# A change to a kernel

A Trainium2 kernel in raw Bass. Each change is traced through the code before it is run; then its result is given, and at the end why.

## The inputs

From the reference program:

~~~python
kernel_name = 'mk_cond_seq_d2_seqx_r8_49dce4'
~~~

The reference program's inputs, by name, type and shape:

~~~text
x: float32 [32, 32, 128]
cond_2048: float32 [32, 256]
mask_BxS_ik0: int32 [32, 32]
L0_cond_ln_g: float32 [128]
L0_cond_ln_b: float32 [128]
L0_cond_ada_w: float32 [384, 256]
L0_cond_ada_b: float32 [384]
L0_cond_in_proj_w: float32 [512, 128]
L0_cond_conv_w: float32 [256, 4]
L0_cond_conv_b: float32 [256]
L0_cond_x_proj_w: float32 [96, 256]
L0_cond_dt_proj_w: float32 [256, 64]
L0_cond_dt_proj_b: float32 [256]
L0_cond_A_log: float32 [256, 16]
L0_cond_D_param: float32 [256]
L0_cond_out_proj_w: float32 [128, 256]
L1_cond_norm_scale: float32 [128]
L1_cond_norm_bias: float32 [128]
L1_cond_Wq: float32 [128, 128]
L1_cond_bq: float32 [128]
L1_cond_Wk: float32 [128, 128]
L1_cond_bk: float32 [128]
L1_cond_Wv: float32 [128, 128]
L1_cond_bv: float32 [128]
L1_cond_film_emb_W: float32 [256, 256]
L1_cond_film_emb_b: float32 [256]
L1_cond_film_norm_scale: float32 [128]
L1_cond_film_norm_bias: float32 [128]
L1_cond_film_out_W: float32 [128, 128]
L1_cond_film_out_b: float32 [128]
~~~

## The kernel

This version passes the check below. Parts that the changes do not touch are left out, as marked.

~~~python
import concourse.bass as bass
from concourse import mybir
from contextlib import ExitStack
B, S, D = 32, 32, 128
DI, N, R, CONV = 256, 16, 64, 4
HEAD = 8
E = 256
EPS = 1e-5
P = 128
HALVES = DI // P
CHUNKS = 2
CB_ = B // CHUNKS
CT = CB_ * S
TILES = CT // P
TB = P // S
KC = E // P
PARTS = 3
BCR = 2 * N
MASKED = -1e30
PACK_ADA = [("cond", KC * B), ("ada_w", KC * 3 * D), ("ada_b", 3), ("ln_g", 1), ("ln_b", 1)]
PACK_SSM = [("ident", P), ("in_w", 2 * DI), ("conv_w", HALVES * CONV), ("conv_b", HALVES), ("xp_dt", HALVES * R),
            ("xp_bc", HALVES * PARTS * BCR), ("dt_w", DI), ("dt_b", HALVES), ("a_log", HALVES * N),
            ("d_skip", HALVES), ("sel_seed", BCR)]
PACK_ATT = [("out_w", HALVES * D), ("norm_s", 1), ("norm_b", 1), ("wq", D), ("wk", D), ("wv", D),
            ("film_w", KC * 2 * D), ("film_b", 2), ("fnorm_s", 1), ("fnorm_b", 1), ("fo_w", D), ("heads", D)]
def columns(pack):
    at, out = 0, {}
    for name, width in pack:
        out[name] = (at, at + width)
        at += width
    return out, at
def mamba_attention_kernel(nc, x, pack_ada, pack_ssm, pack_att, rows, key_rows, mask_row, mask_tok, film_ob, out):
    fp32, bf16, i32 = mybir.dt.float32, mybir.dt.bfloat16, mybir.dt.int32
    ALU, ACT, AX = mybir.AluOpType, mybir.ActivationFunctionType, mybir.AxisListType
    with ExitStack() as ctx:
        def sb(name, shape, dt=fp32):
            return ctx.enter_context(nc.sbuf_tensor(name, shape, dt))
        def pb(name, shape):
            return ctx.enter_context(nc.psum_tensor(name, shape, fp32))
        def sem(name):
            return ctx.enter_context(nc.semaphore(name))
        x_sb = sb("x_sb", [P, CHUNKS * TILES, D])
        at_ada, n_ada = columns(PACK_ADA)
        at_ssm, n_ssm = columns(PACK_SSM)
# ... lines 45 to 54 left out
        def ada(name):
            return ada_sb[:, at_ada[name][0]:at_ada[name][1]]
        def ssm(name):
            return ssm_sb[:, at_ssm[name][0]:at_ssm[name][1]]
        def att(name):
            return att_sb[:, at_att[name][0]:at_att[name][1]]
# ... lines 61 to 71 left out
        d_skip = ssm("d_skip")
        sel_seed = ssm("sel_seed")[0:PARTS * BCR, :]
        out_w = att("out_w").rearrange("p (h e) -> p h e", h=HALVES)
        film_w = att("film_w").rearrange("p (k e) -> p k e", k=KC)
# ... lines 76 to 88 left out
        a_neg = sb("a_neg", [P, HALVES * N])
        sel = sb("sel", [PARTS * BCR, BCR, P], bf16)
        diag_d = sb("diag_d", [P, HALVES, P])
        valid = sb("valid", [P, CHUNKS * TILES])
        half_neg = sb("half_neg", [P, TILES])
        def per_chunk(name, shape, dt=fp32):
            return [sb(f"{name}{c}", shape, dt) for c in range(CHUNKS)]
        def shared(name, shape, dt=fp32):
            return [sb(name, shape, dt)] * CHUNKS
        def norm_buffers(name):
            return {"stats": shared(name + "_stats", [P, TILES, 6]), "mv": shared(name + "_mv", [P, TILES, 2]),
                    "var": shared(name + "_var", [P, TILES]), "rstd": shared(name + "_rstd", [P, TILES]),
                    "hat": shared(name + "_hat", [P, TILES, D])}
        ln0, ln1, ln2 = norm_buffers("ln0"), norm_buffers("ln1"), norm_buffers("ln2")
        xn = shared("xn", [P, CT])
        u = per_chunk("u", [P, HALVES, CT])
        z_s = per_chunk("z_s", [P, HALVES, CT])
        bc_parts = per_chunk("bc_parts", [PARTS * BCR, CT], bf16)
        bc_rest = shared("bc_rest", [PARTS * BCR, CT])
        dt_r = shared("dt_r", [R, CT])
        sp = shared("sp", [P, HALVES, CT])
        dt = per_chunk("dt", [P, HALVES, CT])
        dtu = per_chunk("dtu", [P, HALVES, CT])
        g = shared("g", [P, HALVES, CT])
        x1 = shared("x1", [P, TILES, D])
        x1b = shared("x1b", [P, TILES, D])
        x1n = shared("x1n", [P, CT])
# ... lines 116 to 129 left out
        gate_x = kv[:, 0:2, :, :].rearrange("p t j e -> p (t j e)")
        y1 = shared("y1", [P, TILES, D])
        fh = [xn[0], sb("fh1", [P, CT])]
        res = per_chunk("res", [P, TILES, D])
        RD, RB, RH, RC = 4, 5, 3, 3
        EARLY = 1
        LEAD = 2
# ... lines 137 to 146 left out
        att_banks = [
            {"proj": w0, "x1T": w1, "k": w2, "q": w0, "v": w1, "qT": w0, "kT": w2, "kv": (w1, w2, w0, w1), "y1": w2,
             "yT": w0, "out": y_ps[0]},
            {"proj": w2, "x1T": w1, "k": c_ps[0], "q": c_ps[1], "v": b_ps, "qT": w2, "kT": y_ps[0],
             "kv": (y_ps[1], w0, w1, c_ps[0]), "y1": c_ps[1], "yT": b_ps, "out": w2},
        ]
        bc_banks = [c_ps[0], w0]
# ... lines 154 to 156 left out
        names = """cleared const_gp cond_ready ada_mm ada_biased ln_tmp_ready ln_affine gate_spread gate_mm gate_ready mask_neg film_mm
            film_biased film_affine a_exp_ready a_ready mask_ready
            stat0 aggr0 var0 rstd0 hat0 hat0_T xg_ready xn_ready x_mm z_mm conv_first conv_tap u_ready z_ready
            bc_mm bc_top bc_rest_ready bc_mid bc_ready dtr_mm dtr_ready dt_mm sp_abs sp_relu sp_exp_ready sp_ready dt_ready
            dtu_ready b_mm b_copied drive_ready drive_early decay_ready scan_done c_mm hc_ready y_mm
            g_ready proj_mm gated_ready x1_ready x1b_ready stat1 aggr1 var1 rstd1 hat1 hat1_T x1n_ready
            k_mm k_max_ready k_sub_ready k_exp_ready k_sum_ready k_den_ready k_inv_ready k_soft_ready
            q_mm q_max_ready q_sub_ready q_exp_ready q_sum_ready q_inv_ready v_mm v_ready
# ... lines 165 to 167 left out
        def batches(ap):
            return ap.rearrange("p (b t) -> p b t", t=S)
        def over_steps(ap):
            return ap.unsqueeze(2).broadcast_to([P, CB_, S])
        def over_head(ap):
            return ap.unsqueeze(2).broadcast_to([P, TILES * D // HEAD, HEAD])
        def in_heads(ap):
            return ap.rearrange("p (g e) -> p g e", e=HEAD)
        def mine(c):
            return slice(c * CB_, (c + 1) * CB_)
        def tiled(ap):
            return ap.rearrange("p (t e) -> p t e", e=D)
        def drives(i):
            return i if i > EARLY else i + 1
        block = ctx.enter_context(nc.Block())
        @block.sync
        def _(sync):
            x_v = x.rearrange("(n p) d -> p n d", p=P)
            sync.dma_start(x_sb[:, 0:TILES, :], x_v[:, 0:TILES, :]).then_inc(x_in[0], 16)
            sync.dma_start(ssm_sb[:, :], pack_ssm).then_inc(ssm_in, 16)
            sync.dma_start(x_sb[:, TILES:, :], x_v[:, TILES:, :]).then_inc(x_in[1], 16)
            sync.dma_start(mask_row_i[:, :], mask_row).then_inc(mask_in, 16)
            sync.dma_start(mask_tok_i[:, :], mask_tok).then_inc(mask_in, 16)
            out_v = out.rearrange("(n p) d -> p n d", p=P)
            for c in range(CHUNKS):
                sync.wait_ge(s["res_ready"], c + 1)
                sync.dma_start(out_v[:, c * TILES:(c + 1) * TILES, :], res[c][:, :, :]).then_inc(out_done, 16)
            sync.wait_ge(out_done, 16 * CHUNKS)
        @block.gpsimd
        def _(gp):
            tt, ts = nc.gpsimd.tensor_tensor, nc.gpsimd.tensor_scalar
            def rstd(k, buf, c):
                gp.wait_ge(s[f"var{k}"], c + 1)
                if k == 0 and c == 0:
                    gp.wait_ge(s["cleared"], 5)
                tt(buf["rstd"][c][:, :], buf["var"][c][:, :], half_neg[:, :], ALU.pow).then_inc(s[f"rstd{k}"], 1)
            def drive_step(i):
                c = i // N
                gp.wait_ge(s["b_copied"], i + 1)
                if i >= RD:
                    gp.wait_ge(s["scan_done"], i - RD + 1)
                if i == 0:
                    for h in range(HALVES):
                        gp.wait_ge(s["dtu_ready"], h + 1)
                        last = tt(drive[:, 0, h, :], dtu[0][:, h, :], b_bc[:, 0, :], ALU.mult)
                    last.then_inc(s["drive_ready"], 1)
                    return
                if i % N == 0:
                    gp.wait_ge(s["dtu_ready"], HALVES * (c + 1))
                tt(drive[:, i % RD, :, :], dtu[c][:, :, :],
                   b_bc[:, i % RB, :].unsqueeze(1).broadcast_to([P, HALVES, CT]), ALU.mult).then_inc(s["drive_ready"], 1)
            nc.gpsimd.memset(warm_in[:, :], 0.0).then_inc(s["cleared"], 1)
            nc.gpsimd.memset(half_neg[:, :], -0.5).then_inc(s["cleared"], 1)
            nc.gpsimd.memset(decay[:, :, :, :].rearrange("p r h (b t) -> p (r h b) t", t=S)[:, :, 0:1], 0.0)\
                .then_inc(s["cleared"], 1)
            nc.gpsimd.memset(key_rhs[:, :], 1.0).then_inc(s["cleared"], 1)
            nc.gpsimd.memset(k_big[:, :, :, :], 0.0).then_inc(s["cleared"], 1)
            rstd(0, ln0, 0)
            gp.wait_ge(ssm_in, 16)
            ts(sel[:, :, :], sel_seed.unsqueeze(2).broadcast_to([PARTS * BCR, BCR, P]), 1.0, 0.0, ALU.mult, ALU.add)\
                .then_inc(s["const_gp"], 1)
            for h in range(HALVES):
                ts(diag_d[:, h, :], ident, d_skip[:, h:h + 1], 0.0, ALU.mult, ALU.add).then_inc(s["const_gp"], 1)
            def late_sums(c):
                gp.wait_ge(s["x1_ready"], c + 1)
                gp.wait_ge(row_in, 48)
                tt(x1b[c][:, :, :], x1[c][:, :, :], film_ob_bc[:, :].unsqueeze(1).broadcast_to([P, TILES, D]),
                   ALU.add).then_inc(s["x1b_ready"], 1)
            def adaptive_shift(c):
                gp.wait_ge(s["xg_ready"], c + 1)
                gp.wait_ge(s["ln_affine"], 2)
                tt(batches(xn[c][:, :]), batches(xn[c][:, :]), over_steps(ln_add[:, mine(c)]), ALU.add)\
                    .then_inc(s["xn_ready"], 1)
            def film_shift(c):
                gp.wait_ge(s["fm_ready"], c + 1)
                gp.wait_ge(s["film_affine"], 3)
                tt(batches(fh[c][:, :]), batches(fh[c][:, :]), over_steps(film_add[:, mine(c)]), ALU.add)\
                    .then_inc(s["fh_ready"], 1)
            def soft_keys(c):
                gp.wait_ge(s["k_inv_ready"], c + 1)
                tt(batches(k_soft[c][:, :]), batches(k_exp[c][:, :]), over_steps(k_inv[c][:, :]), ALU.mult)\
                    .then_inc(s["k_soft_ready"], 1)
            gp.wait_ge(s["ada_biased"], 1)
            ts(gate_x.rearrange("p (b t) -> p b t", t=S), adas[:, 2, :].unsqueeze(2).broadcast_to([P, B, S]), 1.0, 0.0,
               ALU.mult, ALU.add).then_inc(s["gate_spread"], 1)
            gp.dma_start(rows_sb[:, :], rows).then_inc(row_in, 16)
            gp.dma_start(key_lhs[:, :], key_rows).then_inc(row_in, 16)
            gp.dma_start(film_ob_bc[:, :], film_ob.partition_broadcast(P)).then_inc(row_in, 16)
            gp.wait_ge(mask_in, 32)
            ts(key_rhs[0:1, :], mask_row_i[:, :], 1.0, MASKED, ALU.is_equal, ALU.mult).then_inc(s["mask_ready"], 1)
            ts(valid[:, :], mask_tok_i[:, :], 1.0, -1.0, ALU.is_equal, ALU.mult).then_inc(s["mask_neg"], 1)
            gp.wait_ge(s["mask_neg"], 1)
            ts(valid[:, :], valid[:, :], 1.0, 1.0, ALU.mult, ALU.add).then_inc(s["mask_ready"], 1)
            rstd(0, ln0, 1)
            drive_step(0)
            for i in range(CHUNKS * N):
                c, n = i // N, i % N
                if i + LEAD < CHUNKS * N:
                    drive_step(i + LEAD)
                if c == 0 and n == 0:
                    adaptive_shift(1)
                if c == 1 and n == 4:
                    rstd(1, ln1, 0)
                if c == 1 and n == 9:
                    soft_keys(0)
                if c == 1 and n == 10:
                    late_sums(0)
                if c == 1 and n == 14:
                    rstd(2, ln2, 0)
            rstd(1, ln1, 1)
            film_shift(0)
            rstd(2, ln2, 1)
            gp.wait_ge(s["res_ready"], 1)
            late_sums(1)
        @block.scalar
        def _(act):
            A = nc.scalar.activation
            act.dma_start(ada_sb[:, :], pack_ada).then_inc(ada_in, 16)
            act.dma_start(att_sb[:, :], pack_att).then_inc(att_in, 16)
            act.wait_ge(ada_in, 16)
            A(cond_s[:, :, :].rearrange("p k b -> p (k b)"), cond_in, ACT.Silu).then_inc(s["cond_ready"], 1)
            def conv_start(c):
                for h, bank in enumerate((w1, w2)):
                    act.wait_ge(s["x_mm"], HALVES * c + h + 1)
                    A(u[c][:, h, :], bank[:, :], ACT.Identity, bias=conv_b[:, h:h + 1],
                      scale=conv_w[:, h, CONV - 1:CONV]).then_inc(s["conv_first"], 1)
            def silu_u(c):
                for h in range(HALVES):
                    act.wait_ge(s["conv_tap"], HALVES * (CONV - 1) * c + HALVES * (CONV - 2) + h + 1)
                    A(u[c][:, h, :], u[c][:, h, :], ACT.Silu).then_inc(s["u_ready"], 1)
            def silu_z(c, banks):
                for h, bank in enumerate(banks):
                    act.wait_ge(s["z_mm"], HALVES * c + h + 1)
                    A(z_s[c][:, h, :], bank[:, :], ACT.Silu).then_inc(s["z_ready"], 1)
            def copy_dt_rows(c):
                act.wait_ge(s["dtr_mm"], c + 1)
                A(dt_r[c][:, :], w0[0:R, :], ACT.Copy).then_inc(s["dtr_ready"], 1)
            def top_bc(c):
                act.wait_ge(s["bc_mm"], c + 1)
                A(bc_parts[c][:, :], bc_banks[c][0:PARTS * BCR, :], ACT.Copy).then_inc(s["bc_top"], 1)
            def copy_gates():
                for c in range(CHUNKS):
                    act.wait_ge(s["gate_mm"], c + 1)
                    A(gate_tok[:, c * TILES:(c + 1) * TILES, :], tiled(c_ps[c][:, :]), ACT.Copy)\
                        .then_inc(s["gate_ready"], 1)
            def softplus(c):
                for h, bank in enumerate((w1, w2)):
                    act.wait_ge(s["dt_mm"], HALVES * c + h + 1)
                    A(sp[c][:, h, :], bank[:, :], ACT.Abs, bias=dt_b[:, h:h + 1]).then_inc(s["sp_abs"], 1)
                    if c:
                        A(dt[c][:, h, :], bank[:, :], ACT.Relu, bias=dt_b[:, h:h + 1]).then_inc(s["sp_relu"], 1)
                act.wait_ge(s["sp_abs"], HALVES * (c + 1))
            def softplus_end(c):
                for h in range(HALVES):
                    A(sp[c][:, h, :], sp[c][:, h, :], ACT.Exp, scale=-1.0).then_inc(s["sp_exp_ready"], 1)
                for h in range(HALVES):
                    act.wait_ge(s["sp_exp_ready"], HALVES * c + h + 1)
                    A(sp[c][:, h, :], sp[c][:, h, :], ACT.Ln, bias=1.0).then_inc(s["sp_ready"], 1)
            def decays(i):
                c, n = i // N, i % N
                if n == 0:
                    act.wait_ge(s["dt_ready"], HALVES * (c + 1))
                    act.wait_ge(s["a_ready"], 1)
                    act.wait_ge(s["cleared"], 3)
                if i >= RD:
                    act.wait_ge(s["scan_done"], i - RD + 1)
                for h in range(HALVES):
                    A(batches(decay[:, i % RD, h, :])[:, :, 1:S], batches(dt[c][:, h, :])[:, :, 1:S], ACT.Exp,
                      scale=a_neg[:, h * N + n:h * N + n + 1]).then_inc(s["decay_ready"], 1)
            def copy_b(i):
                act.wait_ge(s["b_mm"], i + 1)
                if i - RB == EARLY:
                    act.wait_ge(s["drive_early"], 1)
                elif i >= RB:
                    act.wait_ge(s["drive_ready"], drives(i - RB))
                A(b_bc[:, i % RB, :], b_ps[:, :], ACT.Copy).then_inc(s["b_copied"], 1)
            def x1_affine(c):
                act.wait_ge(s["hat1_T"], c + 1)
                if c == 0:
                    act.wait_ge(att_in, 16)
                A(x1n[c][:, :], att_banks[c]["x1T"][:, :], ACT.Identity, bias=att("norm_b"), scale=att("norm_s"))\
                    .then_inc(s["x1n_ready"], 1)
            def values(c):
                act.wait_ge(s["v_mm"], c + 1)
                for t in range(TILES):
                    A(v_sb[c][:, t, :], tiled(att_banks[c]["v"][:, :])[:, t, :], ACT.Copy, scale=valid[:, c * TILES + t:c * TILES + t + 1])\
                        .then_inc(s["v_ready"], 1)
            def key_exp(c):
                act.wait_ge(s["k_sub_ready"], c + 1)
                A(k_exp[c][:, :], k_exp[c][:, :], ACT.Exp).then_inc(s["k_exp_ready"], 1)
            def query_exp(c):
                act.wait_ge(s["q_sub_ready"], c + 1)
                A(q_exp[c][:, :], q_exp[c][:, :], ACT.Exp).then_inc(s["q_exp_ready"], 1)
            def copy_q(c):
                act.wait_ge(s["q_T"], c + 1)
                A(q_cm[c][:, :], att_banks[c]["qT"][:, :], ACT.Copy).then_inc(s["q_cm_ready"], 1)
            def turned(c):
                if c == 0:
                    copy_q(c)
                act.wait_ge(s["k_T"], c + 1)
                act.wait_ge(s["cleared"], 5)
                if c:
                    act.wait_ge(s["kv_mm"], TILES * c)
                for j in range(TB if c == 0 else TB // 2):
                    A(k_big[j * S:(j + 1) * S, :, j, :], tiled(att_banks[c]["kT"][j * S:(j + 1) * S, :]), ACT.Copy)\
                        .then_inc(s["k_big_ready"], 1)
            def film_silu(c):
                act.wait_ge(s["fh_ready"], c + 1)
                A(fh[c][:, :], fh[c][:, :], ACT.Silu).then_inc(s["fs_ready"], 1)
# ... lines 377 to 431 left out
        def _(dve):
            V = nc.vector
            def norm_stats(k, buf, c, src):
                if k:
                    dve.wait_ge(s[("", "x1_ready", "y1_ready")[k]], c + 1)
                for t in range(TILES):
                    V.bn_stats(buf["stats"][c][:, t, :], src(t)).then_inc(s[f"stat{k}"], 1)
                dve.wait_ge(s[f"stat{k}"], TILES * (c + 1))
                for t in range(TILES):
                    V.bn_aggr(buf["mv"][c][:, t, :], buf["stats"][c][:, t, :]).then_inc(s[f"aggr{k}"], 1)
                dve.wait_ge(s[f"aggr{k}"], TILES * (c + 1))
                V.tensor_scalar(buf["var"][c][:, :], buf["mv"][c][:, :, 1:2].rearrange("p t o -> p (t o)"), EPS, None,
                                ALU.add).then_inc(s[f"var{k}"], 1)
            def normalise(k, buf, c, src):
                dve.wait_ge(s[f"rstd{k}"], c + 1)
                for t in range(TILES):
                    V.tensor_scalar(buf["hat"][c][:, t, :], src(t), buf["mv"][c][:, t, 0:1], buf["rstd"][c][:, t:t + 1],
                                    ALU.subtract, ALU.mult).then_inc(s[f"hat{k}"], 1)
            def x_tile(c):
                return lambda t: x_sb[:, c * TILES + t, :]
            def adaptive(c):
                dve.wait_ge(s["hat0_T"], c + 1)
                V.tensor_tensor(batches(xn[c][:, :]), batches(w0[:, :]), over_steps(ln_mul[:, mine(c)]), ALU.mult)\
                    .then_inc(s["xg_ready"], 1)
                if c == 0:
                    dve.wait_ge(s["xg_ready"], c + 1)
                    V.tensor_tensor(batches(xn[c][:, :]), batches(xn[c][:, :]), over_steps(ln_add[:, mine(c)]), ALU.add)\
                        .then_inc(s["xn_ready"], 1)
            def conv_taps(c, backs=range(1, CONV)):
                for back in backs:
                    for h, bank in enumerate((w1, w2)):
                        if back == 1:
                            dve.wait_ge(s["conv_first"], HALVES * c + h + 1)
                        else:
                            dve.wait_ge(s["conv_tap"], HALVES * ((CONV - 1) * c + back - 2) + h + 1)
                        V.scalar_tensor_tensor(
                            out=batches(u[c][:, h, :])[:, :, back:S], in0=batches(bank[:, :])[:, :, 0:S - back],
                            scalar=conv_w[:, h, CONV - 1 - back:CONV - back],
                            in1=batches(u[c][:, h, :])[:, :, back:S], op0=ALU.mult, op1=ALU.add)\
                            .then_inc(s["conv_tap"], 1)
            def rest_bc(c):
                dve.wait_ge(s["bc_top"], c + 1)
                V.tensor_tensor(bc_rest[c][:, :], bc_banks[c][0:PARTS * BCR, :], bc_parts[c][:, :], ALU.subtract)\
                    .then_inc(s["bc_rest_ready"], 1)
            def split_bc(c):
                dve.wait_ge(s["bc_rest_ready"], c + 1)
                for part in range(1, PARTS):
                    r = slice(part * BCR, (part + 1) * BCR)
                    V.tensor_copy(bc_parts[c][r, :], bc_rest[c][r, :]).then_inc(s["bc_mid"], 1)
                dve.wait_ge(s["bc_mid"], 2 * (c + 1))
                V.tensor_tensor(bc_parts[c][r, :], bc_rest[c][r, :], bc_parts[c][r, :], ALU.subtract)\
                    .then_inc(s["bc_ready"], 1)
            def relu_dt(c):
                for h, bank in enumerate((w1, w2)):
                    dve.wait_ge(s["sp_abs"], HALVES * c + h + 1)
                    V.tensor_scalar(dt[c][:, h, :], bank[:, :], dt_b[:, h:h + 1], 0.0, ALU.add, ALU.max)\
                        .then_inc(s["sp_relu"], 1)
            def steps_dt(c, halves=range(HALVES)):
                dve.wait_ge(s["sp_relu"], HALVES * (c + 1))
                for h in halves:
                    dve.wait_ge(s["sp_ready"], HALVES * c + h + 1)
                    V.tensor_tensor(dt[c][:, h, :], sp[c][:, h, :], dt[c][:, h, :], ALU.add).then_inc(s["dt_ready"], 1)
            def steps_dtu(c, halves=range(HALVES)):
                dve.wait_ge(s["u_ready"], HALVES * (c + 1))
                for h in halves:
                    dve.wait_ge(s["dt_ready"], HALVES * c + h + 1)
                    V.tensor_tensor(dtu[c][:, h, :], dt[c][:, h, :], u[c][:, h, :], ALU.mult).then_inc(s["dtu_ready"], 1)
            def drive_early():
                dve.wait_ge(s["dtu_ready"], HALVES)
                dve.wait_ge(s["b_copied"], EARLY + 1)
                V.tensor_tensor(drive[:, EARLY % RD, :, :], dtu[0][:, :, :],
                                b_bc[:, EARLY % RB, :].unsqueeze(1).broadcast_to([P, HALVES, CT]), ALU.mult)\
                    .then_inc(s["drive_early"], 1)
            def scan(i):
                dve.wait_ge(s["decay_ready"], HALVES * (i + 1))
                if i == EARLY:
                    dve.wait_ge(s["drive_early"], 1)
                else:
                    dve.wait_ge(s["drive_ready"], drives(i))
                if i >= RH:
                    dve.wait_ge(s["hc_ready"], i - RH + 1)
                V.tensor_tensor_scan(state[:, i % RH, :, :].rearrange("p h t -> p (h t)"),
                                     decay[:, i % RD, :, :].rearrange("p h t -> p (h t)"),
                                     drive[:, i % RD, :, :].rearrange("p h t -> p (h t)"),
                                     0.0, ALU.mult, ALU.add).then_inc(s["scan_done"], 1)
            def weigh_last(i):
                dve.wait_ge(s["scan_done"], i + 1)
                dve.wait_ge(s["c_mm"], i + 1)
                dve.wait_ge(s["y_mm"], i - RC + 1)
                for h in range(HALVES):
                    V.tensor_tensor(hc[:, i % RC, h, :], state[:, i % RH, h, :], c_ps[i % 2][:, :], ALU.mult)\
                        .then_inc(s["hc_ready"], 1)
            def weigh(i):
                dve.wait_ge(s["scan_done"], i + 1)
                dve.wait_ge(s["c_mm"], i + 1)
                if i >= RC:
                    dve.wait_ge(s["y_mm"], i - RC + 1)
                V.tensor_tensor(hc[:, i % RC, :, :], state[:, i % RH, :, :],
                                c_ps[i % 2][:, :].unsqueeze(1).broadcast_to([P, HALVES, CT]), ALU.mult)\
                    .then_inc(s["hc_ready"], 1)
            def gate_z(c):
                dve.wait_ge(s["z_ready"], HALVES * (c + 1))
                for h in range(HALVES):
                    dve.wait_ge(s["y_mm"], N * (c + 1) + (h if c == CHUNKS - 1 else 0))
                    V.tensor_tensor(g[c][:, h, :], y_ps[h][:, :], z_s[c][:, h, :], ALU.mult).then_inc(s["g_ready"], 1)
            def residual(c):
                dve.wait_ge(s["proj_mm"], c + 1)
                dve.wait_ge(s["gate_ready"], 2)
                V.tensor_tensor(x1[c][:, :, :], tiled(att_banks[c]["proj"][:, :]), gate_tok[:, c * TILES:(c + 1) * TILES, :], ALU.mult)\
                    .then_inc(s["gated_ready"], 1)
                dve.wait_ge(s["gated_ready"], c + 1)
                V.tensor_tensor(x1[c][:, :, :], x1[c][:, :, :], x_sb[:, c * TILES:(c + 1) * TILES, :], ALU.add)\
                    .then_inc(s["x1_ready"], 1)
            def keys(c):
                dve.wait_ge(s["k_mm"], c + 1)
                V.tensor_reduce(k_max[c][:, :], batches(att_banks[c]["k"][:, :]), op=ALU.max, axis=AX.X).then_inc(s["k_max_ready"], 1)
                dve.wait_ge(s["k_max_ready"], c + 1)
                V.tensor_tensor(batches(k_exp[c][:, :]), batches(att_banks[c]["k"][:, :]), over_steps(k_max[c][:, :]), ALU.subtract)\
                    .then_inc(s["k_sub_ready"], 1)
            def queries(c):
                dve.wait_ge(s["q_mm"], c + 1)
                V.tensor_reduce(q_max[c][:, :], in_heads(att_banks[c]["q"][:, :]), op=ALU.max, axis=AX.X).then_inc(s["q_max_ready"], 1)
                dve.wait_ge(s["q_max_ready"], c + 1)
                V.tensor_tensor(in_heads(q_exp[c][:, :]), in_heads(att_banks[c]["q"][:, :]), over_head(q_max[c][:, :]), ALU.subtract)\
                    .then_inc(s["q_sub_ready"], 1)
            def key_sums(c):
                dve.wait_ge(s["k_exp_ready"], c + 1)
                V.tensor_reduce(k_sum[c][:, :], batches(k_exp[c][:, :]), op=ALU.add, axis=AX.X).then_inc(s["k_sum_ready"], 1)
                dve.wait_ge(s["k_sum_ready"], c + 1)
                V.scalar_tensor_tensor(out=k_den[c][:, :], in0=k_max[c][:, :], scalar=MASKED / 2, in1=k_sum[c][:, :],
                                       op0=ALU.is_ge, op1=ALU.mult).then_inc(s["k_den_ready"], 1)
                dve.wait_ge(s["k_den_ready"], c + 1)
                V.reciprocal(k_inv[c][:, :], k_den[c][:, :]).then_inc(s["k_inv_ready"], 1)
            def soft_keys(c):
                dve.wait_ge(s["k_inv_ready"], c + 1)
                V.tensor_tensor(batches(k_soft[c][:, :]), batches(k_exp[c][:, :]), over_steps(k_inv[c][:, :]), ALU.mult)\
                    .then_inc(s["k_soft_ready"], 1)
            def spread_keys(c, js):
                dve.wait_ge(s["k_T"], c + 1)
                dve.wait_ge(s["kv_mm"], TILES * c)
                for j in js:
                    V.tensor_copy(k_big[j * S:(j + 1) * S, :, j, :], tiled(att_banks[c]["kT"][j * S:(j + 1) * S, :]))\
                        .then_inc(s["k_big_ready"], 1)
            def query_sums(c):
                dve.wait_ge(s["q_exp_ready"], c + 1)
                V.tensor_reduce(q_sum[c][:, :], in_heads(q_exp[c][:, :]), op=ALU.add, axis=AX.X)\
                    .then_inc(s["q_sum_ready"], 1)
                dve.wait_ge(s["q_sum_ready"], c + 1)
                V.reciprocal(q_inv[c][:, :], q_sum[c][:, :]).then_inc(s["q_inv_ready"], 1)
            def head_blocks(c, tiles):
                if c:
                    dve.wait_ge(s["y1_mm"], c)
                for t in tiles:
                    bank = att_banks[c]["kv"][t]
                    dve.wait_ge(s["kv_mm"], TILES * c + t + 1)
                    V.tensor_tensor(kv[:, t, :, :], tiled(bank[:, :]), heads.unsqueeze(1).broadcast_to([P, TB, D]),
                                    ALU.mult).then_inc(s["kv_ready"], 1)
            def attended(c):
                dve.wait_ge(s["y1_mm"], c + 1)
                dve.wait_ge(s["q_inv_ready"], c + 1)
                V.tensor_tensor(in_heads(y1[c][:, :, :].rearrange("p t e -> p (t e)")), in_heads(att_banks[c]["y1"][:, :]),
                                over_head(q_inv[c][:, :]), ALU.mult).then_inc(s["y1_ready"], 1)
            def film(c):
                dve.wait_ge(s["hat2_T"], c + 1)
                V.tensor_tensor(batches(fh[c][:, :]), batches(att_banks[c]["yT"][:, :]), over_steps(film_mul[:, mine(c)]), ALU.mult)\
                    .then_inc(s["fm_ready"], 1)
                if c:
                    dve.wait_ge(s["fm_ready"], c + 1)
                    V.tensor_tensor(batches(fh[c][:, :]), batches(fh[c][:, :]), over_steps(film_add[:, mine(c)]), ALU.add)\
                        .then_inc(s["fh_ready"], 1)
            def finish(c):
                dve.wait_ge(s["fo_mm"], c + 1)
                dve.wait_ge(s["x1b_ready"], c + 1)
                V.tensor_tensor(res[c][:, :, :], tiled(att_banks[c]["out"][:, :]), x1b[c][:, :, :], ALU.add).then_inc(s["res_ready"], 1)
            dve.wait_ge(x_in[0], 16)
            norm_stats(0, ln0, 0, x_tile(0))
            normalise(0, ln0, 0, x_tile(0))
            dve.wait_ge(s["ada_mm"], 1)
            V.tensor_tensor(adas[:, :, :], w1[:, 0:3 * B].rearrange("p (m b) -> p m b", b=B),
                            ada("ada_b").unsqueeze(2).broadcast_to([P, 3, B]), ALU.add).then_inc(s["ada_biased"], 1)
            dve.wait_ge(s["ada_biased"], 1)
            V.tensor_scalar(ln_tmp[:, :], adas[:, 1, :], 1.0, ada("ln_b"), ALU.add, ALU.mult).then_inc(s["ln_tmp_ready"], 1)
            V.tensor_scalar(ln_mul[:, :], adas[:, 1, :], 1.0, ada("ln_g"), ALU.add, ALU.mult).then_inc(s["ln_affine"], 1)
            dve.wait_ge(s["ln_tmp_ready"], 1)
            V.tensor_tensor(ln_add[:, :], ln_tmp[:, :], adas[:, 0, :], ALU.add).then_inc(s["ln_affine"], 1)
            dve.wait_ge(s["ln_affine"], 2)
            adaptive(0)
            conv_taps(0)
            dve.wait_ge(x_in[1], 16)
            dve.wait_ge(s["hat0_T"], 1)
            norm_stats(0, ln0, 1, x_tile(1))
            normalise(0, ln0, 1, x_tile(1))
            dve.wait_ge(s["a_exp_ready"], 1)
            V.tensor_scalar(a_neg[:, :], a_exp[:, :], -1.0, None, ALU.mult).then_inc(s["a_ready"], 1)
            relu_dt(0)
            rest_bc(0)
            split_bc(0)
            for h in range(HALVES):
                steps_dt(0, (h,))
                steps_dtu(0, (h,))
            adaptive(1)
            drive_early()
            def film_constants():
                dve.wait_ge(s["film_mm"], 1)
                V.tensor_tensor(films[:, :, :], w1[:, 0:2 * B].rearrange("p (m b) -> p m b", b=B),
                                att("film_b").unsqueeze(2).broadcast_to([P, 2, B]), ALU.add).then_inc(s["film_biased"], 1)
                dve.wait_ge(s["film_biased"], 1)
                V.tensor_scalar(film_mul[:, :], films[:, 0, :], 1.0, att("fnorm_s"), ALU.add, ALU.mult)\
                    .then_inc(s["film_affine"], 1)
                V.tensor_scalar(film_tmp[:, :], films[:, 0, :], 1.0, att("fnorm_b"), ALU.add, ALU.mult)\
                    .then_inc(s["film_affine"], 1)
                dve.wait_ge(s["film_affine"], 2)
                V.tensor_tensor(film_add[:, :], film_tmp[:, :], films[:, 1, :], ALU.add).then_inc(s["film_affine"], 1)
            for i in range(CHUNKS * N):
                c, n = i // N, i % N
                scan(i)
                if i > 0:
                    weigh(i - 1)
                if c == 0 and 3 <= n < 3 + CONV - 1:
                    conv_taps(1, (n - 2,))
                if c == 0 and n == 14:
                    film_constants()
                if c == 0 and n == 11:
                    rest_bc(1)
                    split_bc(1)
                if c == 0 and n == 12:
                    steps_dt(1)
                if c == 0 and n == 13:
                    steps_dtu(1)
                if c == 1 and n == 1:
                    gate_z(0)
                if c == 1 and n == 3:
                    residual(0)
                if c == 1 and n == 4:
                    norm_stats(1, ln1, 0, lambda t: x1[0][:, t, :])
                if c == 1 and n == 5:
                    normalise(1, ln1, 0, lambda t: x1[0][:, t, :])
                if c == 1 and n == 8:
                    keys(0)
                if c == 1 and n == 9:
                    queries(0)
                    key_sums(0)
                if c == 1 and n == 10:
                    query_sums(0)
                if c == 1 and n == 12:
                    head_blocks(0, (0, 1, 2))
                if c == 1 and n == 13:
                    head_blocks(0, (3,))
                if c == 1 and n == 14:
                    attended(0)
                    norm_stats(2, ln2, 0, lambda t: y1[0][:, t, :])
            weigh_last(CHUNKS * N - 1)
            normalise(2, ln2, 0, lambda t: y1[0][:, t, :])
            gate_z(1)
            residual(1)
            norm_stats(1, ln1, 1, lambda t: x1[1][:, t, :])
            film(0)
            normalise(1, ln1, 1, lambda t: x1[1][:, t, :])
            keys(1)
            queries(1)
            key_sums(1)
            soft_keys(1)
            query_sums(1)
            spread_keys(1, range(TB // 2, TB))
            head_blocks(1, range(TILES))
            attended(1)
            norm_stats(2, ln2, 1, lambda t: y1[1][:, t, :])
            finish(0)
            normalise(2, ln2, 1, lambda t: y1[1][:, t, :])
            film(1)
            finish(1)
        @block.tensor
        def _(pe):
            mm = nc.tensor.matmul
            def turn(bank, src, done, ready=None, before=0):
                for t in range(TILES):
                    if ready is not None:
                        pe.wait_ge(ready, before + t + 1)
                    last = nc.tensor.transpose(bank[:, t * P:(t + 1) * P], src(t), ident)
                last.then_inc(done, 1)
            def in_proj(c):
                if c:
                    pe.wait_ge(s["bc_rest_ready"], c)
                turn(w0, lambda t: ln0["hat"][c][:, t, :], s["hat0_T"], s["hat0"], TILES * c)
            def in_proj_x(c):
                pe.wait_ge(s["xn_ready"], c + 1)
                if c:
                    pe.wait_ge(s["sp_relu"], HALVES * c)
                for h, bank in enumerate((w1, w2)):
                    mm(bank[:, :], in_w[:, h, :], xn[c][:, :], start=True, stop=True).then_inc(s["x_mm"], 1)
            def in_proj_z(c, h, bank):
                if c and h:
                    pe.wait_ge(s["conv_tap"], HALVES * (CONV - 1) * (c + 1))
                mm(bank[:, :], in_w[:, HALVES + h, :], xn[c][:, :], start=True, stop=True).then_inc(s["z_mm"], 1)
            def project_dt(c):
                pe.wait_ge(s["u_ready"], HALVES * (c + 1))
                if c:
                    pe.wait_ge(s["z_ready"], HALVES * c + 1)
                for h in range(HALVES):
                    last = mm(w0[0:R, :], xp_dt[:, h, :], u[c][:, h, :], start=(h == 0), stop=(h == HALVES - 1))
                last.then_inc(s["dtr_mm"], 1)
            def dt_proj(c):
                pe.wait_ge(s["dtr_ready"], c + 1)
                if c:
                    pe.wait_ge(s["z_ready"], HALVES * (c + 1))
                for h, bank in enumerate((w1, w2)):
                    mm(bank[:, :], dt_w[:, h, :], dt_r[c][:, :], start=True, stop=True).then_inc(s["dt_mm"], 1)
            def project_bc(c, halves=range(HALVES)):
                bank = bc_banks[c]
                if c == 0:
                    pe.wait_ge(s["gate_ready"], 1)
                for h in halves:
                    last = mm(bank[0:PARTS * BCR, :], xp_bc[:, h, :], u[c][:, h, :], start=(h == 0), stop=(h == HALVES - 1))
                if h == HALVES - 1:
                    last.then_inc(s["bc_mm"], 1)
            def spread_b(i):
                c, n = i // N, i % N
                if n == 0:
                    pe.wait_ge(s["bc_ready"], c + 1)
                if i == 0:
                    pe.wait_ge(s["const_gp"], 1)
                if i >= 1:
                    pe.wait_ge(s["b_copied"], i)
                mm(b_ps[:, :], sel[:, n, :], bc_parts[c][:, :], start=True, stop=True).then_inc(s["b_mm"], 1)
            def spread_c(i):
                c, n = i // N, i % N
                if i >= 2:
                    pe.wait_ge(s["hc_ready"], i - 1)
                mm(c_ps[i % 2][:, :], sel[:, N + n, :], bc_parts[c][:, :], start=True, stop=True).then_inc(s["c_mm"], 1)
            def skip_term(c):
                pe.wait_ge(s["const_gp"], 1 + HALVES)
                if c:
                    pe.wait_ge(s["g_ready"], HALVES * c)
                else:
                    pe.wait_ge(s["z_ready"], HALVES)
                for h in range(HALVES):
                    mm(y_ps[h][:, :], diag_d[:, h, :], u[c][:, h, :], start=True, stop=False)
            def sum_states(i):
                n = i % N
                pe.wait_ge(s["hc_ready"], i + 1)
                for h in range(HALVES):
                    last = mm(y_ps[h][:, :], ident, hc[:, i % RC, h, :], start=False, stop=(n == N - 1))
                last.then_inc(s["y_mm"], 1)
            def sum_last(i):
                for h in range(HALVES):
                    pe.wait_ge(s["hc_ready"], i + 1 + h)
                    mm(y_ps[h][:, :], ident, hc[:, i % RC, h, :], start=False, stop=True).then_inc(s["y_mm"], 1)
            def out_proj(c):
                if c == 0:
                    pe.wait_ge(s["bc_rest_ready"], CHUNKS)
                    pe.wait_ge(att_in, 16)
                else:
                    pe.wait_ge(s["y1_ready"], c)
                for h in range(HALVES):
                    pe.wait_ge(s["g_ready"], HALVES * c + h + 1)
                    for t in range(TILES):
                        last = mm(att_banks[c]["proj"][:, t * D:(t + 1) * D], g[c][:, h, t * P:(t + 1) * P], out_w[:, h, :],
                                  start=(h == 0 and t == 0), stop=(h == HALVES - 1 and t == TILES - 1))
                last.then_inc(s["proj_mm"], 1)
            def turn_x1(c):
                if c == 0:
                    pe.wait_ge(s["film_biased"], 1)
                else:
                    pe.wait_ge(s["kv_ready"], TILES * c)
                turn(att_banks[c]["x1T"], lambda t: ln1["hat"][c][:, t, :], s["hat1_T"], s["hat1"], TILES * c)
            def bias_first(c, bank, bias):
                mm(bank[:, :], ones_row, bias.unsqueeze(1).broadcast_to([1, TILES, D]), start=True, stop=False)
            def key_bias(c):
                pe.wait_ge(row_in, 48)
                pe.wait_ge(s["mask_ready"], 2)
                mm(att_banks[c]["k"][:, :], key_lhs[:, :], key_rhs[:, c * CT:(c + 1) * CT], start=True, stop=False)
            def key_proj(c):
                pe.wait_ge(s["x1n_ready"], c + 1)
                mm(att_banks[c]["k"][:, :], att("wk"), x1n[c][:, :], start=False, stop=True).then_inc(s["k_mm"], 1)
            def token_proj(c, bank, weight, done):
                for t in range(TILES):
                    last = mm(bank[:, t * D:(t + 1) * D], x1n[c][:, t * P:(t + 1) * P], att(weight),
                              start=False, stop=(t == TILES - 1))
                last.then_inc(done, 1)
            def query_bias(c):
                if c == 0:
                    pe.wait_ge(s["gated_ready"], 1)
                bias_first(c, att_banks[c]["q"], bq_row)
            def value_bias(c):
                if c:
                    pe.wait_ge(s["b_copied"], CHUNKS * N)
                bias_first(c, att_banks[c]["v"], bv_row)
            def turn_q(c):
                pe.wait_ge(s["q_exp_ready"], c + 1)
                if c:
                    pe.wait_ge(s["gated_ready"], c + 1)
                turn(att_banks[c]["qT"], lambda t: q_exp[c][:, t * P:(t + 1) * P], s["q_T"])
            def turn_k(c):
                pe.wait_ge(s["k_soft_ready"], c + 1)
                turn(att_banks[c]["kT"], lambda t: k_soft[c][:, t * P:(t + 1) * P], s["k_T"])
            def key_values(c, tiles):
                pe.wait_ge(s["v_ready"], TILES * (c + 1))
                pe.wait_ge(s["k_big_ready"], TB * (c + 1))
                if c == 0:
                    pe.wait_ge(s["q_cm_ready"], 1)
                for t in tiles:
                    if t == 3 and c == 0:
                        pe.wait_ge(s["kv_ready"], 1)
                    mm(att_banks[c]["kv"][t][:, :], v_sb[c][:, t, :], k_big[:, t, :, :].rearrange("p j e -> p (j e)"),
                       start=True, stop=True).then_inc(s["kv_mm"], 1)
            def attend(c):
                pe.wait_ge(s["q_cm_ready"], c + 1)
                for t in range(TILES):
                    pe.wait_ge(s["kv_ready"], TILES * c + max(t + 1, 2))
                    for j in range(TB):
                        last = mm(att_banks[c]["y1"][j * S:(j + 1) * S, t * D:(t + 1) * D],
                                  q_cm[c][:, (t * TB + j) * S:(t * TB + j + 1) * S], kv[:, t, j, :],
                                  start=True, stop=True, tile_position=(0, j * S))
                last.then_inc(s["y1_mm"], 1)
            def turn_y(c):
                if c:
                    pe.wait_ge(s["v_ready"], TILES * (c + 1))
                turn(att_banks[c]["yT"], lambda t: ln2["hat"][c][:, t, :], s["hat2_T"], s["hat2"], TILES * c)
            def film_out(c):
                pe.wait_ge(s["fs_ready"], c + 1)
                for t in range(TILES):
                    last = mm(att_banks[c]["out"][:, t * D:(t + 1) * D], fh[c][:, t * P:(t + 1) * P], att("fo_w"), start=True, stop=True)
                last.then_inc(s["fo_mm"], 1)
            def film_factors():
                pe.wait_ge(att_in, 16)
                pe.wait_ge(s["sp_relu"], HALVES * CHUNKS)
                for m in range(2):
                    for k in range(KC):
                        last = mm(w1[:, m * B:(m + 1) * B], film_w[:, k, m * D:(m + 1) * D], cond_s[:, k, :],
                                  start=(k == 0), stop=(k == KC - 1))
                last.then_inc(s["film_mm"], 1)
            def turn_gate():
                pe.wait_ge(s["gate_spread"], 1)
                for c in range(CHUNKS):
                    turn(c_ps[c], lambda t: gate_x[:, c * CT + t * P:c * CT + (t + 1) * P], s["gate_mm"])
            def keep_warm(bank, count):
                for _ in range(count):
                    mm(bank[:, 0:P], warm_in[:, :], warm_in[:, :], start=True, stop=True)
# ... lines 870 to 966 left out
def kernel(**inputs):
# ... lines 968 to 971 left out
    def slices(a):
        return np.ascontiguousarray(a.reshape(-1, P, a.shape[-1]).transpose(1, 0, 2)).reshape(P, -1)
    def column(a):
        return slices(a.reshape(-1, 1))
    def high(a):
        return np.concatenate([a, np.zeros((P - a.shape[0], a.shape[1]), a.dtype)])
    eye = np.eye(P, dtype=np.float32)
    xp = w["L0_cond_x_proj_w"].T
    parts = {
# ... lines 981 to 983 left out
        "conv_b": column(w["L0_cond_conv_b"]), "xp_dt": slices(xp[:, :R]),
        "xp_bc": slices(np.concatenate([xp[:, R:]] * PARTS, axis=1)), "dt_w": high(w["L0_cond_dt_proj_w"].T),
        "dt_b": column(w["L0_cond_dt_proj_b"]), "a_log": slices(w["L0_cond_A_log"]),
        "d_skip": column(w["L0_cond_D_param"]),
# ... lines 988 to 995 left out
    def pack(names):
        return np.ascontiguousarray(np.concatenate([parts[name] for name, _ in names], axis=1))
# ... lines 998 to 1007 left out
    args = [nc.dram_tensor(f"in_{n}_dram", a.shape, mybir.dt.from_np(a.dtype), kind="ExternalInput").ap()
            for n, a in feeds.items()]
    out = nc.dram_tensor("out_0_dram", (B * S, D), mybir.dt.float32, kind="ExternalOutput").ap()
# ... lines 1011 to 1014 left out
~~~

## The check

Each version is built for the chip and then run in the instruction-level simulator with its race detector on. The run must end, and the outputs must be finite and agree with the reference within bounds. A version can fail by a data race, a semaphore race, a deadlock, NaN or inf, wrong values, a read of memory that it has not written, or a refusal by the build. The simulator fills memory that was never written with NaN and refuses most reads of bytes that still belong to an earlier tile.

## Change 1, to the kernel above

~~~diff
--- before.py
+++ after.py
@@ -228,6 +228,24 @@
                 .then_inc(s["const_gp"], 1)
             for h in range(HALVES):
                 ts(diag_d[:, h, :], ident, d_skip[:, h:h + 1], 0.0, ALU.mult, ALU.add).then_inc(s["const_gp"], 1)
+            def steps_dt(c):
+                gp.wait_ge(s["sp_relu"], HALVES * (c + 1))
+                for h in range(HALVES):
+                    gp.wait_ge(s["sp_ready"], HALVES * c + h + 1)
+                    tt(dt[c][:, h, :], sp[c][:, h, :], dt[c][:, h, :], ALU.add).then_inc(s["dt_ready"], 1)
+            def steps_dtu(c, h):
+                gp.wait_ge(s["u_ready"], HALVES * (c + 1))
+                gp.wait_ge(s["dt_ready"], HALVES * c + h + 1)
+                tt(dtu[c][:, h, :], dt[c][:, h, :], u[c][:, h, :], ALU.mult).then_inc(s["dtu_ready"], 1)
+            def add_x(c):
+                gp.wait_ge(s["gated_ready"], c + 1)
+                tt(x1[c][:, :, :], x1[c][:, :, :], x_sb[:, c * TILES:(c + 1) * TILES, :], ALU.add)\
+                    .then_inc(s["x1_ready"], 1)
+            def normalise(k, buf, c, src):
+                gp.wait_ge(s[f"rstd{k}"], c + 1)
+                for t in range(TILES):
+                    ts(buf["hat"][c][:, t, :], src[c][:, t, :], buf["mv"][c][:, t, 0:1], buf["rstd"][c][:, t:t + 1],
+                       ALU.subtract, ALU.mult).then_inc(s[f"hat{k}"], 1)
             def late_sums(c):
                 gp.wait_ge(s["x1_ready"], c + 1)
                 gp.wait_ge(row_in, 48)
@@ -266,14 +284,22 @@
                     drive_step(i + LEAD)
                 if c == 0 and n == 0:
                     adaptive_shift(1)
+                if c == 0 and n == 11:
+                    steps_dt(1)
+                if c == 0 and n in (12, 13):
+                    steps_dtu(1, n - 12)
+                if c == 1 and n == 3:
+                    add_x(0)
                 if c == 1 and n == 4:
                     rstd(1, ln1, 0)
+                    normalise(1, ln1, 0, x1)
                 if c == 1 and n == 9:
                     soft_keys(0)
                 if c == 1 and n == 10:
                     late_sums(0)
                 if c == 1 and n == 14:
                     rstd(2, ln2, 0)
+                    normalise(2, ln2, 0, y1)
             rstd(1, ln1, 1)
             film_shift(0)
             rstd(2, ln2, 1)
@@ -539,9 +565,10 @@
                 dve.wait_ge(s["gate_ready"], 2)
                 V.tensor_tensor(x1[c][:, :, :], tiled(att_banks[c]["proj"][:, :]), gate_tok[:, c * TILES:(c + 1) * TILES, :], ALU.mult)\
                     .then_inc(s["gated_ready"], 1)
-                dve.wait_ge(s["gated_ready"], c + 1)
-                V.tensor_tensor(x1[c][:, :, :], x1[c][:, :, :], x_sb[:, c * TILES:(c + 1) * TILES, :], ALU.add)\
-                    .then_inc(s["x1_ready"], 1)
+                if c:
+                    dve.wait_ge(s["gated_ready"], c + 1)
+                    V.tensor_tensor(x1[c][:, :, :], x1[c][:, :, :], x_sb[:, c * TILES:(c + 1) * TILES, :], ALU.add)\
+                        .then_inc(s["x1_ready"], 1)
             def keys(c):
                 dve.wait_ge(s["k_mm"], c + 1)
                 V.tensor_reduce(k_max[c][:, :], batches(att_banks[c]["k"][:, :]), op=ALU.max, axis=AX.X).then_inc(s["k_max_ready"], 1)
@@ -654,18 +681,12 @@
                 if c == 0 and n == 11:
                     rest_bc(1)
                     split_bc(1)
-                if c == 0 and n == 12:
-                    steps_dt(1)
-                if c == 0 and n == 13:
-                    steps_dtu(1)
                 if c == 1 and n == 1:
                     gate_z(0)
                 if c == 1 and n == 3:
                     residual(0)
                 if c == 1 and n == 4:
                     norm_stats(1, ln1, 0, lambda t: x1[0][:, t, :])
-                if c == 1 and n == 5:
-                    normalise(1, ln1, 0, lambda t: x1[0][:, t, :])
                 if c == 1 and n == 8:
                     keys(0)
                 if c == 1 and n == 9:
@@ -681,7 +702,6 @@
                     attended(0)
                     norm_stats(2, ln2, 0, lambda t: y1[0][:, t, :])
             weigh_last(CHUNKS * N - 1)
-            normalise(2, ln2, 0, lambda t: y1[0][:, t, :])
             gate_z(1)
             residual(1)
             norm_stats(1, ln1, 1, lambda t: x1[1][:, t, :])
~~~

### Trace

1. The hunks, in order.
 - Pool gains `steps_dt`, `steps_dtu`, `add_x` and `normalise`. They touch `dt`, `sp`, `dtu`, `u`, `x1`, `y1`, `x_sb`, `mv`, `rstd` and `hat`, and the semaphores `sp_relu`, `sp_ready`, `dt_ready`, `u_ready`, `dtu_ready`, `gated_ready`, `x1_ready`, `rstd1/2` and `hat1/2`.
 - The Pool loop calls them at i=11, 12, 13, 19, 20 and 30.
 - Vector's `residual` keeps its add only for c=1.
 - The Vector loop loses `steps_dt(1)`, `steps_dtu(1)` and `normalise(1, ln1, 0)`.
 - The Vector tail loses `normalise(2, ln2, 0)`.

2. Operand legality. All new operands are SBUF tensors, and none is a PSUM bank: `sp`, `dt`, `dtu`, `u`, `x1`, `x_sb`, `hat` and `y1` all come from `sb`. `src[c][:, t, :]` indexes `x1` or `y1`, and `y1` is visibly a `shared` list. The two pointer scalars `mv[...0:1]` and `rstd[...t:t+1]` are both fp32. Pool `ts` with a `[P,1]` scalar already appears in `diag_d`; the two-pointer form is the same instruction with the same dtype on both scalars. No printed line makes it illegal.

3. `steps_dt(1)` at i=11. `gp.wait_ge(s["sp_relu"], 4)`: two increments come from Vector's `relu_dt(0)` and two from ACT's `if c:` Relu into `dt[1]`. Four is the total, so both halves of `dt[1]` are written. `sp_ready` 3 and 4 come from ACT's Ln for c=1. Both inputs are covered. The in-place write is partition by partition, with the same pattern in and out.

4. Can Pool's `dt_ready` increments stand in for Vector's? Vector makes 1 and 2. Pool's `drive_step(0)` waits for `dtu_ready` 1 and 2, and those Vector ops waited for `dt_ready` 1 and 2. Pool's 3 and 4 are therefore ordered behind them. ACT's `decays(16)` waits for 4, the total.

5. `steps_dtu(1, 0)` at i=12 waits for `u_ready` 4 and `dt_ready` 3; `steps_dtu(1, 1)` at i=13 waits for `dt_ready` 4. The Trainium skill's GPSIMD page says program order does not hold one Pool core behind another, but here every read has a semaphore wait in front anyway. `dtu_ready` becomes 3, then 4. At i=14 `drive_step(16)` has `gp.wait_ge(s["dtu_ready"], HALVES * (c + 1))`, which is 4, before reading `dtu[1]`. That closes the read.

6. Does Pool blocking at i=11 starve anything that must run first? `drive_step(13)` is already issued, so Vector can finish scan(13). Its own needs are `scan_done` 10 and `b_copied` 14. Before the change Vector blocked after scan(12) and weigh(11) until `sp_ready` 4, so ACT's `softplus_end(1)` cannot need a later scan. The remaining new limit is `copy_b(i)`, which waits for `drives(i-5)`. With drives 0 and 2 to 13 done, `drive_ready` is 13, allowing `copy_b` up to i=18. Only a `copy_b(19)` ahead of `softplus_end(1)` would lock up. ACT's loop is left out (partly left out: kernel); a lead that large before step 13 has no support in the printed lines.

7. What went with the removed Vector waits (`sp_relu` 4, `sp_ready` 4, `u_ready` 4)? `film_constants` at n=14 reads w1 after `film_mm`, and PE's `film_factors` itself waits for `sp_relu` 4. Scan(16) waits for a drive that Pool issues after `dtu_ready` 4. Later Vector work is therefore behind the moved ops through `drive_ready`.

8. `add_x(0)` at i=19. Pool first issues `drive_step(21)` (`scan_done` 18), then waits for `gated_ready` 1. Vector reaches `residual(0)` after scan(19), whose drive was issued at Pool i=17. No cycle. Does Pool see `x_sb[:, 0:4, :]` as loaded? Vector waited for `x_in[0]` long before `gated_ready`, so the order is transitive. `x1_ready` becomes 1 by Pool.

9. Vector at i=20 runs scan(20) (drive from Pool i=18), weigh(19) and `norm_stats(1, ln1, 0)`, which waits for `x1_ready` 1. `late_sums(0)` at i=26 also waits for `x1_ready` 1. The second `x1_ready` increment, by Vector in `residual(1)`, follows Vector's own wait for the first. The two writers of that count are ordered.

10. `normalise(1, ln1, 0, x1)` at i=20. `rstd` waits for `var1` 1, which Vector raises after its `aggr1` wait, so `mv` is complete. `normalise` then waits for `rstd1` 1, its own producer. `hat1` goes 1 to 4. Was the shared `hat` free? This is the first use of `ln1["hat"]`. Pool is past `drive_step(22)`, so scans 21 and 22 can go on.

11. Reuse of ln1 by c=1. `norm_stats(1, ln1, 1)` overwrites the shared `stats`, `mv` and `var`, and `residual(1)` overwrites the shared `x1`. Before them Vector passed `keys(0)`: `k_mm` 1 depends on `x1n_ready` 1, that on `hat1_T` 1, and `turn` waits for `hat1` 1 to 4. Pool's reads of `x1`, `mv` and `rstd` are finished by then. The same chain orders Vector's `hat1` 5 to 8 behind Pool's four. `late_sums(0)` reading `x1` keeps its place before drives 29 to 31, which scans 29 to 31 wait for.

12. `normalise(2, ln2, 0, y1)` at i=30. No drive remains to issue at i=30, and drive(31) went out at i=29. `rstd2` waits for `var2` 1, after Vector's `attended(0)` and statistics. Pool then raises `hat2` to 4 and goes on to `rstd(1, ln1, 1)`, needing `var1` 2, which Vector gives after `residual(1)` without needing anything later from Pool. No cycle.

13. Does Vector overwrite `y1` or ln2 while Pool reads? Vector's tail is `weigh_last`, `gate_z(1)`, `residual(1)`, `norm_stats(1, ln1, 1)` and then `film(0)`. `film(0)` waits for `hat2_T` 1, which needs `hat2` 4. Only afterwards come `attended(1)` (`y1`), `norm_stats(2, ln2, 1)` (`mv`, `var`) and `normalise(2, ln2, 1)` (`hat`). All are covered.

14. `hat2` can now arrive before `weigh_last`. Does PE lose an order? `turn_y(0)` writes w0. Its last reader was `head_blocks` t=2, and `attend(0)` waited for `kv_ready` 4. After it `out_proj(1)` writes w2 behind `y1_ready` 1 and `g_ready` 3 and 4. `query_bias(1)` writes `c_ps[1]` without a wait and leans on `sum_last`, which waits for `hc_ready` 32 and 33. PE's order is left out; if `sum_last` stands before it, the bank is free. Since `g_ready` 3 needs `y_mm` from `sum_last`, anything behind `out_proj(1)` is safe.

15. Weighing. No fault is found in the printed lines. The riskiest new access is Pool's read of the shared `y1` and ln2 statistics late in the run, closed by `dve.wait_ge(s["hat2_T"], c + 1)` in `film(0)`. What remains open is the unprinted ACT and PE order in steps 6 and 14. The forecast is a pass.

Verdict before the run: it passes the check (chance of passing: 85 in 100).

### Result

The version passed the check.

## Why change 1 passed

A near version failed with a data race:

~~~text
RaceCondition: Serialization hazard (Pool instruction with Q7 core 2 reading SBUF partitions 32-47 then Pool instruction with Q7 core 0 reading SBUF partitions 32-47): the earlier instruction is Pool instruction #36 and engine Pool is only synchronized with Pool instructions through #34 when the current instruction issues; two Q7 cores both reading, or both writing, the same 16 SBUF partitions at the same time can corrupt data and hang the Pool engine (seen on trn2 hardware). Make the Pool engine wait for the earlier instruction's completion before it issues the current one.
Earlier instruction:
[cut]
~~~

From that version to this one:

~~~diff
--- before.py
+++ after.py
@@ -229,11 +229,4 @@
             for h in range(HALVES):
                 ts(diag_d[:, h, :], ident, d_skip[:, h:h + 1], 0.0, ALU.mult, ALU.add).then_inc(s["const_gp"], 1)
-            def split_bc(c):
-                gp.wait_ge(s["bc_rest_ready"], c + 1)
-                for part in range(1, PARTS):
-                    r = slice(part * BCR, (part + 1) * BCR)
-                    ts(bc_parts[c][r, :], bc_rest[c][r, :], 1.0, 0.0, ALU.mult, ALU.add).then_inc(s["bc_mid"], 1)
-                gp.wait_ge(s["bc_mid"], 2 * (c + 1))
-                tt(bc_parts[c][r, :], bc_rest[c][r, :], bc_parts[c][r, :], ALU.subtract).then_inc(s["bc_ready"], 1)
             def steps_dt(c):
                 gp.wait_ge(s["sp_relu"], HALVES * (c + 1))
@@ -292,6 +285,4 @@
                 if c == 0 and n == 0:
                     adaptive_shift(1)
-                if c == 0 and n == 10:
-                    split_bc(1)
                 if c == 0 and n == 11:
                     steps_dt(1)
@@ -688,6 +679,7 @@
                 if c == 0 and n == 14:
                     film_constants()
-                if c == 0 and n == 10:
+                if c == 0 and n == 11:
                     rest_bc(1)
+                    split_bc(1)
                 if c == 1 and n == 1:
                     gate_z(0)
~~~

The rule comes from the message: two Q7 cores must not both read, or both write, the same 16 partitions in Pool instructions that nothing separates. Cores are counted from the operand's start partition.

The near version's Pool `split_bc` sliced `r = slice(part * BCR, (part + 1) * BCR)` with BCR = 32, so its operands start at partitions 32 and 64. An instruction starting at 0 reads partitions 32-47 with core 2; one starting at 32 reads them with core 0. That is the reported pair. Likely the earlier one is `drive_step(12)`, issued just before `split_bc(1)` at n = 10. The wait on `bc_rest_ready` concerns Vector's work and does not make Pool wait for its own preceding instruction.

The passing version returns `split_bc(1)` to Vector, beside `rest_bc(1)` at n = 11. Every Pool compute operand printed now starts at partition 0. The added ones all use `[:, ...]`, as in `dt[c][:, h, :]`, `x1[c][:, :, :]` and `buf["hat"][c][:, t, :]`, so each core keeps the same 16 partitions from one instruction to the next. The data handoffs also hold, for example `drive_step(16)` waits for `dtu_ready` 4, and `film(0)` waits for `hat2_T` before Vector reuses `y1` and the ln2 buffers.

On a chip. No chip run of this version is shown, and a pass in the simulator leaves that open.

The trace in hindsight. The forecast was right. Steps 3 to 5 and 8 to 13 decided it by following each moved operation to its producer and its next overwrite. 

One risk was left open: step 2 checked memory, dtype and scalars but no start partition, and step 5 raised the Q7 cores only for reads after writes. Neither states that all Pool operands start at 0, which is what keeps the near version's hazard away.

Steps 6 and 14 rested on left-out ACT and PE order. The pass settles both for the simulator: no deadlock at Pool's i=11 and no reported conflict on `c_ps[1]`.

To carry over. When compute work moves from Vector to Pool, check each operand's start partition against the neighbouring Pool instructions.
